# A change to a kernel

A Trainium2 kernel in Tile for eight cores. Each change is traced through the code before it is run; then its result is given, and at the end why.

## The inputs

From the reference program:

~~~python
kernel_name = 'mk_decoder_preln_d1_seqx_r8_e352e4'
_drawn_inputs = setup_float32
~~~

## The kernel

This version passes the check below.

~~~python
from concourse import mybir
import concourse.bass as bass
AF = mybir.ActivationFunctionType
ALU = mybir.AluOpType
BF = mybir.dt.bfloat16
F32 = mybir.dt.float32
U32 = mybir.dt.uint32
RANKS = ("core_a", "core_b", "hbm")
NEG = -1.0e30
EPS = 1e-5
def input_shard_spec():
    return {"x": (RANKS, None, None), "ctx_1024": (RANKS, None, None)}
def kernel(tc, ins, outs):
    nc = tc.nc
    PE, ACT, DVE, POOL = nc.tensor, nc.scalar, nc.vector, nc.gpsimd
    PSUM = bass.MemoryType.PSUM
    out = outs[0]
    G = 2
    NB = 4
    xin = ins["x"][:, :, :].rearrange("b s d -> (b s) d")
    cin = ins["ctx_1024"][:, :, :].rearrange("b s d -> (b s) d")
    cst = tc.tile_pool(name="cst", bufs=1)
    wk = tc.tile_pool(name="wk", bufs=1)
    pacc = tc.tile_pool(name="pacc", bufs=1, space=PSUM)
    pS = tc.tile_pool(name="pS", bufs=4, space=PSUM)
    pW = tc.tile_pool(name="pW", bufs=1, space=PSUM)
    pM = tc.tile_pool(name="pM", bufs=2, space=PSUM)
    with cst as cst, wk as wk, pacc as pacc, pS as pS, pM as pM, pW as pW:
        ACT.preload_act_table_set("natural_log_exp_and_others")
        def W(name, shape=(128, 128)):
            return cst.tile(list(shape), BF, name=name)
        BQ, BK, BV, BO, BQ2, BK2, BV2, BO2, BG = range(9)
        brow = W("brow", (128, 9 * 128))
        x_sb = [W(f"x{g}", (128, 2, 128)) for g in range(G)]
        c_sb = W("c", (128, G, 2, 128))
        xr = W("xr", (128, G, 2, 128))
        def ldw(eng, name, key):
            t = W(name)
            eng.dma_start(out=t[:], in_=ins[key][:, :])
            return t
        def ldb(eng, k, key, n=128):
            eng.dma_start(out=brow[0:1, k * 128:k * 128 + n], in_=ins[key][0:n].unsqueeze(0))
        def nosync(inst, prev, why):
            tc.add_manual_dep(inst.ins, prev.ins.name, mybir.DependencyInfo(
                mybir.DependencyClass.NoSync, mybir.DependencyReason.DATA), reason=why)
        bc = W("bc", (128, 6))
        bcf = cst.tile([128, 6], F32, name="bcf")
        def ldc(eng, k, key):
            eng.dma_start(out=bc[:, k:k + 1], in_=ins[key][:].unsqueeze(1))
        sp = nc.sync
        sp.dma_start(out=x_sb[0][:], in_=xin[0:256, :].rearrange("(q p) d -> p q d", q=2))
        wq = ldw(sp, "wq", "L0_attn_Wq")
        wkk = ldw(sp, "wkk", "L0_attn_Wk")
        sp.dma_start(out=x_sb[1][:], in_=xin[256:512, :].rearrange("(q p) d -> p q d", q=2))
        wv = ldw(sp, "wv", "L0_attn_Wv")
        sp.dma_start(out=c_sb[:].rearrange("p g q d -> p (g q) d"), in_=cin.rearrange("(k p) d -> p k d", p=128))
        wk2 = ldw(sp, "wk2", "L0_xattn_Wk")
        wv2 = ldw(sp, "wv2", "L0_xattn_Wv")
        wq2 = ldw(sp, "wq2", "L0_xattn_Wq")
        wo2 = ldw(sp, "wo2", "L0_xattn_Wo")
        sp.dma_start(out=xr[:].rearrange("p g q d -> p g (q d)"), in_=xin.rearrange("(g p q) d -> p g (q d)", g=G, q=2))
        wo = ldw(sp, "wo", "L0_attn_Wo")
        ldb(sp, BO, "L0_attn_bo")
        sw = POOL
        ident = W("ident")
        DVE.memset(ident[:], 1.0)
        POOL.affine_select(out=ident[:], in_=ident[:], compare_op=ALU.is_equal, fill=0.0, base=0,
                           pattern=[[-1, 128]], channel_multiplier=1)
        m16 = cst.tile([128, 16], F32, name="m16")
        DVE.memset(m16[:], 1.0)
        POOL.affine_select(out=m16[:], in_=m16[:], compare_op=ALU.is_ge, fill=0.0, base=0,
                           pattern=[[-8, 16]], channel_multiplier=1)
        POOL.affine_select(out=m16[:], in_=m16[:], compare_op=ALU.is_ge, fill=0.0, base=7,
                           pattern=[[8, 16]], channel_multiplier=-1)
        cm = W("cm", (128, 2, 64))
        DVE.memset(cm[:], 0.0)
        pl_last = POOL.affine_select(out=cm[0:64], in_=cm[0:64], compare_op=ALU.is_ge, fill=NEG, base=0,
                                     pattern=[[0, 2], [-1, 64]], channel_multiplier=1)
        with tc.issue_after(pl_last.ins):
            ldc(sw, 0, "L0_attn_bq")
            ldc(sw, 1, "L0_attn_bk")
            rel = W("rel", (64, 8))
            sw.dma_start(out=rel[:], in_=ins["L0_attn_rel_key"][192:256, :])
            ldc(sw, 2, "L0_attn_bv")
            ldc(sw, 3, "L0_xattn_bk")
            ldc(sw, 4, "L0_xattn_bq")
            ldc(sw, 5, "L0_xattn_bv")
            ldb(sw, BO2, "L0_xattn_bo")
            w1 = W("w1", (128, 4, 128))
            sw.dma_start(out=w1[:], in_=ins["L0_ffn_W1"][:, :, :].rearrange("e r d -> (e r) d").rearrange("(c p) d -> p c d", p=128))
            wg = W("wg", (8, 128))
            sw.dma_start(out=wg[:], in_=ins["L0_ffn_Wg"][:, :])
            ldb(sw, BG, "L0_ffn_bg", 8)
            w2 = W("w2", (128, 8, 64))
            sw.dma_start(out=w2[:], in_=ins["L0_ffn_W2"][:, :, :].rearrange("e d r -> d e r"))
            iota8 = cst.tile([128, 8], F32, name="iota8")
            pl_last = POOL.iota(iota8[:], pattern=[[1, 8]], base=0, channel_multiplier=0, allow_small_or_imprecise_dtypes=True)
        e0 = W("e0", (128, 256))
        DVE.memset(e0[:], 0.0)
        DVE.memset(e0[0:1, :], 1.0)
        ones = W("ones", (128, 256))
        DVE.memset(ones[:], 1.0)
        mhalf = cst.tile([128, 2], F32, name="mhalf")
        DVE.memset(mhalf[:], -0.5)
        epsb = cst.tile([128, 1], F32, name="epsb")
        DVE.memset(epsb[:], EPS)
        m4 = cst.tile([128, 4], F32, name="m4")
        DVE.tensor_reduce(m4[:], m16[:].rearrange("p (t h) -> p h t", t=4), mybir.AxisListType.X, ALU.add)
        mask4 = W("mask4", (128, 4, 256))
        for h in range(4):
            DVE.tensor_scalar(mask4[:, h, :], ones[:], m4[:, h:h + 1], None, ALU.mult)
        vb = [[W(f"vb{a}{g}", (128, NB, 2, 4, 9)) for g in range(G)] for a in range(2)]
        for a in range(2):
            for g in range(G):
                DVE.memset(vb[a][g][:, :, :, :, 8:9], 1.0)
        rr = W("rr", (128, 192))
        DVE.memset(rr[:, 128:192], 0.0)
        relr = W("relr", (64, 2, 2, 2, 4, 8))
        DVE.memset(relr[:], 0.0)
        wps = pW.tile([128, 512], F32, name="wps")
        def warm(n, after=None, cols=128):
            for _ in range(n):
                i = PE.matmul(wps[:, 0:cols], e0[:, 0:128], ones[:, 0:cols], start=True, stop=True, skip_group_check=True)
                if after is not None:
                    nosync(i, after, "fills an idle gap")
        def build_rr(prev):
            for u in range(2):
                nosync(DVE.tensor_copy(relr[:, u, :, u, :, :], rel[:].unsqueeze(1).unsqueeze(1).broadcast_to([64, 2, 4, 8])),
                       prev, "rel lands later")
            nosync(DVE.tensor_copy(bcf[:, 0:2], bc[:, 0:2]), prev, "lands later")
            t = pM.tile([128, 512], F32, name="m")
            for u in range(2):
                PE.matmul(t[:, u * 64:(u + 1) * 64], relr[:, u].rearrange("p w u h d -> p (w u h d)"), ident[0:64, 0:64],
                          start=True, stop=True, skip_group_check=True)
            DVE.tensor_copy(rr[:, 0:128], t[:, 0:128])
        def tpose(dst, srcs, eng, view=None, add=None):
            n = len(srcs)
            w = srcs[0].shape[0]
            ps = pM.tile([128, 1024], BF, name="m")
            for k, s in enumerate(srcs):
                PE.transpose(ps[:, k * w:(k + 1) * w], s, ident[0:w, 0:w])
            src = ps[:, 0:n * w]
            if view is not None:
                src = view(src)
            if add is not None:
                DVE.tensor_scalar(dst, src, add, None, ALU.add)
            elif eng is ACT:
                ACT.copy(dst, src)
            else:
                DVE.tensor_copy(dst, src)
        def bias_lhs(k):
            return brow[0:1, k * 128:(k + 1) * 128]
        acc_t = pacc.tile([128, G, 2, 128], F32, name="acc")
        acc = [acc_t[:, g] for g in range(G)]
        def ln(src, g, tag):
            st = wk.tile([128, 2, 6], F32, name=f"st{tag}{g}")
            mv = wk.tile([128, 2, 2], F32, name=f"mv{tag}{g}")
            rs = wk.tile([128, 2], F32, name=f"rs{tag}{g}")
            xn = wk.tile([128, 2, 128], BF, name=f"xn{tag}{g}")
            for q in range(2):
                DVE.bn_stats(st[:, q, :], src[:, q, :])
            for q in range(2):
                DVE.bn_aggr(mv[:, q, :], st[:, q, :])
            if tag == "c":
                POOL.tensor_scalar(rs[:], mv[:, :, 1], EPS, None, ALU.add)
                POOL.tensor_tensor(rs[:], rs[:], mhalf[:], ALU.pow)
            else:
                ACT.activation(rs[:], mv[:, :, 1], AF.Ln, bias=epsb[:, 0:1])
                ACT.activation(rs[:], rs[:], AF.Exp, scale=-0.5)
            for q in range(2):
                LASTX[0] = DVE.tensor_scalar(xn[:, q, :], src[:, q, :], mv[:, q, 0:1], rs[:, q:q + 1], ALU.subtract, ALU.mult)
            return xn
        LASTX = [None]
        def tp_x(xn, g, tag):
            xt = wk.tile([128, 256], BF, name=f"xt{tag}{g}")
            tpose(xt[:], [xn[:, 0, :], xn[:, 1, :]], DVE)
            return xt[:]
        def k_proj(a, g, lhsT, srcT, bk):
            ps = pM.tile([128, 512], F32, name="m")
            PE.matmul(ps[:, 0:256], lhsT, srcT, start=True, stop=True)
            kt = wk.tile([128, NB, 64], BF, name=f"kt{a}{g}")
            ACT.activation(kt[:].rearrange("p b j -> p (b j)"), ps[:, 0:256], AF.Identity, bias=bcf[:, bk:bk + 1])
            return kt
        def v_proj(a, g, wmat, srcT):
            ps = pM.tile([128, 512], F32, name="m")
            for b in range(NB):
                for u in range(2):
                    PE.matmul(ps[u * 64:(u + 1) * 64, b * 64:(b + 1) * 64], srcT[:, b * 64:(b + 1) * 64],
                              wmat.rearrange("k (w u n) -> k w u n", w=2, u=2)[:, :, u, :], start=True,
                              stop=True, tile_position=(0, u * 64), skip_group_check=True)
            ACT.copy(vb[a][g][:, :, :, :, 0:8], ps[:, 0:256].rearrange("p (b w h d) -> p b w h d", b=NB, w=2, d=8))
        def q_proj(a, g, lhsT, srcT, bq):
            ps = pM.tile([128, 512], F32, name="m")
            PE.matmul(ps[:, 0:256], lhsT, srcT, start=True, stop=True)
            qs = wk.tile([128, 256], BF, name=f"qs{a}{g}")
            DVE.tensor_scalar(qs[:], ps[:, 0:256], bcf[:, bq:bq + 1], None, ALU.add)
            qm = wk.tile([128, 4, 256], BF, name=f"qm{a}{g}")
            DVE.tensor_tensor(qm[:], qs[:].unsqueeze(1).broadcast_to([128, 4, 256]), mask4[:], ALU.mult)
            return qm
        def new_pt(a, g):
            return wk.tile([128, 2, 4, NB, 64], BF, name=f"pt{a}{g}")
        def s2_mask(ih):
            ss = []
            for w in range(2):
                s = pS.tile([128, 4, NB, 32], F32, name="s")
                ss.append(s)
                PE.matmul(s[:].rearrange("p h b i -> p (h b) i"), cm[:].rearrange("p u j -> p (u j)"),
                          ident[:, ih * 32:(ih + 1) * 32].unsqueeze(1).broadcast_to([128, 16, 32]), start=True, stop=False, skip_group_check=True)
            return ss
        def s2_qk(ss, ih, qm, kt):
            for b in range(NB):
                c0 = b * 64 + ih * 32
                for w in range(2):
                    for u in range(2):
                        r0 = (w * 2 + u) * 32
                        PE.matmul(ss[w][u * 64:(u + 1) * 64, :, b, :], kt[r0:r0 + 32, b, :], qm[r0:r0 + 32, :, c0:c0 + 32],
                                  start=False, stop=False, tile_position=(r0, u * 64), skip_group_check=True)
        def s2_bias(ss, ih, qm, pt):
            for ii in range(32):
                i = ih * 32 + ii
                for w in range(2):
                    PE.matmul(ss[w][:, :, :, ii], rr[w * 64:(w + 1) * 64, 63 - i:191 - i],
                              qm[w * 64:(w + 1) * 64].rearrange("p h (b i) -> p h b i", b=NB)[:, :, :, i],
                              start=False, stop=(ii == 31), tile_position=(w * 64, 0), skip_group_check=True)
            for w in range(2):
                ACT.activation(pt[:, w, :, :, ih * 32:(ih + 1) * 32], ss[w][:], AF.Exp, scale=8 ** -0.5)
        def s5(bp, qm, kt, pt):
            qv = qm[:].rearrange("p h (q b i) -> p h b q i", q=2, b=NB)
            ss = [pS.tile([128, 4, 2, 64], F32, name="s") for w in range(2)]
            for x in range(2):
                for w in range(2):
                    for u in range(2):
                        r0 = (w * 2 + u) * 32
                        PE.matmul(ss[w][u * 64:(u + 1) * 64, :, x, :], kt[r0:r0 + 32, bp * 2 + x, :], qv[r0:r0 + 32, :, bp * 2 + x],
                                  start=True, stop=True, tile_position=(r0, u * 64), skip_group_check=True)
            for w in range(2):
                LAST[0] = ACT.activation(pt[:, w, :, bp * 2:bp * 2 + 2, :], ss[w][:], AF.Exp)
        LAST = [None]
        def av(a, g, pt):
            o = [pS.tile([128, 512], F32, name="s") for u in range(2)]
            for w in range(2):
                for b in range(NB):
                    for h in range(4):
                        for u in range(2):
                            bp, xx = b // 2, b % 2
                            c0 = ((bp * 2 + w) * 4 + h) * 9
                            PE.matmul(o[u][xx * 64:(xx + 1) * 64, c0:c0 + 9],
                                      pt[u * 64:(u + 1) * 64, w, h, b, :], vb[a][g][u * 64:(u + 1) * 64, b, w, h, :],
                                      start=True, stop=True, tile_position=(u * 64, xx * 64), skip_group_check=True)
            rz = wk.tile([128, 2, 4, 4], F32, name=f"rz{a}{g}")
            on = wk.tile([128, 4, 2, 4, 8], BF, name=f"on{a}{g}")
            for u in range(2):
                ov = o[u][:, 0:144].rearrange("p (k h n) -> p k h n", n=9, h=4)
                DVE.reciprocal(rz[:, u], ov[:, :, :, 8])
                DVE.tensor_tensor(on[:, :, u], ov[:, :, :, 0:8], rz[:, u].unsqueeze(3).broadcast_to([128, 4, 4, 8]), ALU.mult)
            return on
        def tp_o(a, g, on):
            ot = wk.tile([128, 256], BF, name=f"ot{a}{g}")
            ov2 = on[:].rearrange("p (bp w) u h d -> p bp (w u h d)", bp=2)
            bv = bcf[:, 2 + 3 * a:3 + 3 * a]
            if a == 0:
                tpose(ot[:], [ov2[:, 0, :], ov2[:, 1, :]], DVE, add=bv)
                return ot[:].rearrange("d (p q) -> d q p", q=2)
            tpose(ot[:].rearrange("d (q b i) -> d b q i", q=2, b=NB), [ov2[:, 0, :], ov2[:, 1, :]], DVE,
                  view=lambda s: s.rearrange("d (b q i) -> d b q i", q=2, b=NB), add=bv)
            return ot[:].rearrange("d (q p) -> d q p", q=2)
        def w_o(g, lhs, wo_):
            for q in range(2):
                PE.matmul(acc[g][:, q, :], lhs[:, q, :], wo_, start=False, stop=True, skip_group_check=True)
        def init_acc():
            PE.matmul(acc_t[:].rearrange("p g q d -> p (g q d)"), ident[:], xr[:].rearrange("p g q d -> p (g q d)"), start=True, stop=False, skip_group_check=True)
            PE.matmul(acc_t[:].rearrange("p g q d -> p (g q) d"), e0[0:1, 0:128], bias_lhs(BO).unsqueeze(1).broadcast_to([1, 4, 128]), start=False, stop=True, skip_group_check=True)
        def bias_o2(g):
            PE.matmul(acc[g], e0[0:1, 0:128], bias_lhs(BO2).unsqueeze(1).broadcast_to([1, 2, 128]), start=False, stop=True, skip_group_check=True)
        def tp_c(g):
            ct = wk.tile([128, 256], BF, name=f"ct{g}")
            tpose(ct[:], [c_sb[:, g, 0, :], c_sb[:, g, 1, :]], DVE)
            return ct[:]
        def late(inst):
            tc.add_manual_dep(inst.ins, LAST[0].ins.name, mybir.DependencyInfo(
                mybir.DependencyClass.NoSync, mybir.DependencyReason.DATA), reason="one table switch")
        def logits(g, xt):
            lg = pM.tile([128, 512], F32, name="m")
            for q in range(2):
                PE.matmul(lg[:, q * 8:q * 8 + 8], xt[:, q * 128:(q + 1) * 128], wgt[:], start=True, stop=False, skip_group_check=True)
                PE.matmul(lg[:, q * 8:q * 8 + 8], e0[0:1, 0:128], brow[0:1, BG * 128:BG * 128 + 8], start=False, stop=True, skip_group_check=True)
            ls = wk.tile([128, 2, 8], F32, name=f"ls{g}")
            DVE.tensor_copy(ls[:].rearrange("p q e -> p (q e)"), lg[:, 0:16])
            m8 = wk.tile([128, 2, 8], F32, name=f"m8{g}")
            ix = wk.tile([128, 2, 8], U32, name=f"ix{g}")
            for q in range(2):
                DVE.max(m8[:, q, :], ls[:, q, :])
            for q in range(2):
                DVE.max_index(ix[:, q, :], m8[:, q, :], ls[:, q, :])
            df = wk.tile([128, 2], F32, name=f"df{g}")
            DVE.tensor_tensor(df[:], m8[:, :, 0], m8[:, :, 1], ALU.subtract)
            th = wk.tile([128, 2], F32, name=f"th{g}")
            late(ACT.activation(th[:], df[:], AF.Tanh, scale=0.5))
            ixf = wk.tile([128, 2, 2], F32, name=f"ixf{g}")
            DVE.tensor_copy(ixf[:], ix[:, :, 0:2])
            eq = wk.tile([128, 4, 8], F32, name=f"eq{g}")
            DVE.tensor_tensor(eq[:], iota8[:].unsqueeze(1).broadcast_to([128, 4, 8]),
                              ixf[:].rearrange("p q k -> p (q k)").unsqueeze(2).broadcast_to([128, 4, 8]), ALU.is_equal)
            gw = wk.tile([128, 2, 2], F32, name=f"gw{g}")
            DVE.tensor_scalar(gw[:, :, 0], th[:], 1.0, None, ALU.add)
            DVE.tensor_scalar(gw[:, :, 1], th[:], -1.0, 1.0, ALU.mult, ALU.add)
            DVE.tensor_tensor(eq[:], eq[:], gw[:].rearrange("p q k -> p (q k)").unsqueeze(2).broadcast_to([128, 4, 8]), ALU.mult)
            gt = wk.tile([128, 2, 8], BF, name=f"gt{g}")
            eqv = eq[:].rearrange("p (q k) e -> p q k e", q=2)
            DVE.tensor_tensor(gt[:], eqv[:, :, 0, :], eqv[:, :, 1, :], ALU.add)
            return gt
        def hidden(g, xt):
            hs = wk.tile([128, 4, 256], BF, name=f"hs{g}")
            for ch in range(2):
                h = pS.tile([128, 512], F32, name="s")
                for k in range(2):
                    PE.matmul(h[:, k * 256:(k + 1) * 256], w1t[:, ch * 2 + k, :], xt[:], start=True, stop=True, skip_group_check=True)
                late(ACT.activation(hs[:, ch * 2:ch * 2 + 2, :].rearrange("p c t -> p (c t)"), h[:], AF.Gelu))
            return hs
        def gated(g, hs, gt):
            hg = wk.tile([128, 4, 256], BF, name=f"hg{g}")
            for ch in range(2):
                gp = pS.tile([128, 512], F32, name="s")
                for k in range(2):
                    for q in range(2):
                        c0 = k * 256 + q * 128
                        e = (ch * 2 + k) * 2
                        for z in range(2):
                            PE.matmul(gp[z * 64:(z + 1) * 64, c0:c0 + 128], gt[:, q, e + z:e + z + 1].broadcast_to([128, 64]), ident[:],
                                      start=True, stop=True, tile_position=(0, z * 64), skip_group_check=True)
                DVE.tensor_tensor(hg[:, ch * 2:ch * 2 + 2, :].rearrange("p c t -> p (c t)"),
                                  hs[:, ch * 2:ch * 2 + 2, :].rearrange("p c t -> p (c t)"), gp[:], ALU.mult)
            return hg
        def w_2(g, hg, c):
            for q in range(2):
                PE.matmul(acc[g][:, q, :], hg[:, c, q * 128:(q + 1) * 128], w2t[:, c, :], start=False, stop=(c == 3), skip_group_check=True)
        def send(g):
            ACT.copy(res[g][:], acc[g])
            incs.append(cc.remote_dma_broadcast_einops(every[g][:].rearrange("p r q d -> p r (q d)"), res[g][:].rearrange("p q d -> p (q d)"),
                                                       remote_sem=cc.sems[g], repeat="R p f -> S p R f"))
        res = [wk.tile([128, 2, 128], BF, name=f"res{g}") for g in range(G)]
        every = [wk.tile([128, 8, 2, 128], BF, name=f"every{g}") for g in range(G)]
        incs = []
        PEE = mybir.EngineType.PE
        with tc.collective(replica_groups=[list(range(8))], shared_outs=[e[:] for e in every], sems=G) as cc, \
                tc.manual_schedule(engines={PEE}):
            warm(18, cols=256)
            xn = [ln(x_sb[g], g, "a") for g in range(G)]
            xa = tp_x(xn[0], 0, "a")
            build_rr(LASTX[0])
            warm(8)
            qA = q_proj(0, 0, wq[:], xa, 0)
            kA = k_proj(0, 0, wkk[:], xa, 1)
            xb = tp_x(xn[1], 1, "a")
            v_proj(0, 0, wv[:], xa)
            warm(8)
            m0 = s2_mask(0)
            s2_qk(m0, 0, qA, kA)
            qB = q_proj(0, 1, wq[:], xb, 0)
            pA = new_pt(0, 0)
            s2_bias(m0, 0, qA, pA)
            m1 = s2_mask(1)
            s2_qk(m1, 1, qA, kA)
            kB = k_proj(0, 1, wkk[:], xb, 1)
            v_proj(0, 1, wv[:], xb)
            s2_bias(m1, 1, qA, pA)
            DVE.tensor_copy(bcf[:, 2:6], bc[:, 2:6])
            wx = W("wx", (128, 4, 128))
            tpose(wx[:].rearrange("p a b -> p (a b)"), [wk2[:], wv2[:], wq2[:], wo2[:]], DVE)
            m0 = s2_mask(0)
            s2_qk(m0, 0, qB, kB)
            onA = av(0, 0, pA)
            pB = new_pt(0, 1)
            s2_bias(m0, 0, qB, pB)
            init_acc()
            otA = tp_o(0, 0, onA)
            cA = tp_c(0)
            w_o(0, otA, wo[:])
            xnA = ln(acc[0], 0, "b")
            m1 = s2_mask(1)
            s2_qk(m1, 1, qB, kB)
            s2_bias(m1, 1, qB, pB)
            kA = k_proj(1, 0, wx[:, 0, :], cA, 3)
            v_proj(1, 0, wx[:, 1, :], cA)
            xa = tp_x(xnA, 0, "b")
            bias_o2(0)
            cB = tp_c(1)
            qA = q_proj(1, 0, wx[:, 2, :], xa, 4)
            onB = av(0, 1, pB)
            kB = k_proj(1, 1, wx[:, 0, :], cB, 3)
            pA = new_pt(1, 0)
            s5(0, qA, kA, pA)
            otB = tp_o(0, 1, onB)
            s5(1, qA, kA, pA)
            w_o(1, otB, wo[:])
            xnB = ln(acc[1], 1, "b")
            v_proj(1, 1, wx[:, 1, :], cB)
            w1t = W("w1t", (128, 4, 128))
            tpose(w1t[:].rearrange("p a b -> p (a b)"), [w1[:, c, :] for c in range(4)], ACT)
            w2t = W("w2t", (128, 4, 128))
            tpose(w2t[:].rearrange("p a b -> p (a b)"), [w2[:].rearrange("p e r -> p (e r)")[:, c * 128:(c + 1) * 128] for c in range(4)], ACT)
            wgt = W("wgt", (128, 8))
            tpose(wgt[:], [wg[:]], ACT)
            onA = av(1, 0, pA)
            xb = tp_x(xnB, 1, "b")
            bias_o2(1)
            qB = q_proj(1, 1, wx[:, 2, :], xb, 4)
            otA = tp_o(1, 0, onA)
            w_o(0, otA, wx[:, 3, :])
            xnA = ln(acc[0], 0, "c")
            warm(6)
            pB = new_pt(1, 1)
            s5(0, qB, kB, pB)
            s5(1, qB, kB, pB)
            pl = ACT.preload_act_table_set("gelu_and_others")
            late(pl)
            LAST[0] = pl
            warm(8)
            xa = tp_x(xnA, 0, "c")
            warm(4)
            gtA = logits(0, xa)
            hA = hidden(0, xa)
            onB = av(1, 1, pB)
            warm(8)
            otB = tp_o(1, 1, onB)
            warm(4)
            w_o(1, otB, wx[:, 3, :])
            xnB = ln(acc[1], 1, "c")
            hgA = gated(0, hA, gtA)
            for c in range(4):
                w_2(0, hgA, c)
            send(0)
            warm(10)
            xb = tp_x(xnB, 1, "c")
            warm(4)
            gtB = logits(1, xb)
            hB = hidden(1, xb)
            warm(16)
            hgB = gated(1, hB, gtB)
            for c in range(4):
                w_2(1, hgB, c)
            send(1)
            for g in range(G):
                cc.wait_inc(cc.sems[g], incs[g], acquire=[every[g][:]])
                nc.sync.dma_start(
                    out=out[:, :, :].rearrange("b s d -> (b s) d").rearrange("(r g p q) d -> g p r (q d)", r=8, g=G, q=2)[g],
                    in_=every[g][:].rearrange("p r q d -> p r (q d)"))
~~~

## The check

Each version is built for the chip and then run in the instruction-level simulator with its race detector on. The run must end, and the outputs must be finite and agree with the reference within bounds. A version can fail by a data race, a semaphore race, a deadlock, NaN or inf, wrong values, a read of memory that it has not written, or a refusal by the build. The simulator fills memory that was never written with NaN and refuses most reads of bytes that still belong to an earlier tile. Tile gives a tile its slot at its first write; tiles of one tag take their slots in the order in which the code first writes them, while other ready work may be reordered; a deadlock over slots is found when the kernel is built. The race detector takes semaphore waits and drains, with what follows from them, as order. Queue order serves between TensorE's matmuls and transposes, except in the row-tile case below; on another engine it does not order a compute instruction's write after an earlier compute instruction's read, whatever the distance. It also counts as data races, when nothing orders them, two engines on one PSUM bank and 32-partition quadrant, reads included; two matmuls from different row tiles of one tiling mode into one bank and quadrant; and two Pool instructions in which different Q7 cores both read or both write the same 16 partitions, the cores being counted from each operand's start partition. A wait on an engine's compute instruction covers its earlier compute instructions. Most reads of SBUF or PSUM bytes last written under another tensor's name are refused, padding included.

## Change 1, to the kernel above

~~~diff
--- before.py
+++ after.py
@@ -51,8 +51,10 @@
         sp.dma_start(out=x_sb[0][:], in_=xin[0:256, :].rearrange("(q p) d -> p q d", q=2))
         wq = ldw(sp, "wq", "L0_attn_Wq")
         wkk = ldw(sp, "wkk", "L0_attn_Wk")
+        ldc(sp, 0, "L0_attn_bq")
         sp.dma_start(out=x_sb[1][:], in_=xin[256:512, :].rearrange("(q p) d -> p q d", q=2))
         wv = ldw(sp, "wv", "L0_attn_Wv")
+        ldc(sp, 1, "L0_attn_bk")
         sp.dma_start(out=c_sb[:].rearrange("p g q d -> p (g q) d"), in_=cin.rearrange("(k p) d -> p k d", p=128))
         wk2 = ldw(sp, "wk2", "L0_xattn_Wk")
         wv2 = ldw(sp, "wv2", "L0_xattn_Wv")
@@ -77,8 +79,6 @@
         pl_last = POOL.affine_select(out=cm[0:64], in_=cm[0:64], compare_op=ALU.is_ge, fill=NEG, base=0,
                                      pattern=[[0, 2], [-1, 64]], channel_multiplier=1)
         with tc.issue_after(pl_last.ins):
-            ldc(sw, 0, "L0_attn_bq")
-            ldc(sw, 1, "L0_attn_bk")
             rel = W("rel", (64, 8))
             sw.dma_start(out=rel[:], in_=ins["L0_attn_rel_key"][192:256, :])
             ldc(sw, 2, "L0_attn_bv")
@@ -334,7 +334,7 @@
         def w_2(g, hg, c):
             for q in range(2):
                 PE.matmul(acc[g][:, q, :], hg[:, c, q * 128:(q + 1) * 128], w2t[:, c, :], start=False, stop=(c == 3), skip_group_check=True)
-        def send(g):
+        def send(g, cc):
             ACT.copy(res[g][:], acc[g])
             incs.append(cc.remote_dma_broadcast_einops(every[g][:].rearrange("p r q d -> p r (q d)"), res[g][:].rearrange("p q d -> p (q d)"),
                                                        remote_sem=cc.sems[g], repeat="R p f -> S p R f"))
@@ -342,27 +342,26 @@
         every = [wk.tile([128, 8, 2, 128], BF, name=f"every{g}") for g in range(G)]
         incs = []
         PEE = mybir.EngineType.PE
-        with tc.collective(replica_groups=[list(range(8))], shared_outs=[e[:] for e in every], sems=G) as cc, \
-                tc.manual_schedule(engines={PEE}):
-            warm(18, cols=256)
+        with tc.manual_schedule(engines={PEE}):
+            warm(13, cols=256)
             xn = [ln(x_sb[g], g, "a") for g in range(G)]
             xa = tp_x(xn[0], 0, "a")
-            build_rr(LASTX[0])
-            warm(8)
+            warm(3)
             qA = q_proj(0, 0, wq[:], xa, 0)
             kA = k_proj(0, 0, wkk[:], xa, 1)
+            v_proj(0, 0, wv[:], xa)
             xb = tp_x(xn[1], 1, "a")
-            v_proj(0, 0, wv[:], xa)
-            warm(8)
+            build_rr(LASTX[0])
             m0 = s2_mask(0)
+            init_acc()
+            qB = q_proj(0, 1, wq[:], xb, 0)
+            kB = k_proj(0, 1, wkk[:], xb, 1)
+            v_proj(0, 1, wv[:], xb)
             s2_qk(m0, 0, qA, kA)
-            qB = q_proj(0, 1, wq[:], xb, 0)
             pA = new_pt(0, 0)
             s2_bias(m0, 0, qA, pA)
             m1 = s2_mask(1)
             s2_qk(m1, 1, qA, kA)
-            kB = k_proj(0, 1, wkk[:], xb, 1)
-            v_proj(0, 1, wv[:], xb)
             s2_bias(m1, 1, qA, pA)
             DVE.tensor_copy(bcf[:, 2:6], bc[:, 2:6])
             wx = W("wx", (128, 4, 128))
@@ -372,7 +371,6 @@
             onA = av(0, 0, pA)
             pB = new_pt(0, 1)
             s2_bias(m0, 0, qB, pB)
-            init_acc()
             otA = tp_o(0, 0, onA)
             cA = tp_c(0)
             w_o(0, otA, wo[:])
@@ -426,22 +424,23 @@
             warm(4)
             w_o(1, otB, wx[:, 3, :])
             xnB = ln(acc[1], 1, "c")
-            hgA = gated(0, hA, gtA)
-            for c in range(4):
-                w_2(0, hgA, c)
-            send(0)
-            warm(10)
-            xb = tp_x(xnB, 1, "c")
-            warm(4)
-            gtB = logits(1, xb)
-            hB = hidden(1, xb)
-            warm(16)
-            hgB = gated(1, hB, gtB)
-            for c in range(4):
-                w_2(1, hgB, c)
-            send(1)
-            for g in range(G):
-                cc.wait_inc(cc.sems[g], incs[g], acquire=[every[g][:]])
-                nc.sync.dma_start(
-                    out=out[:, :, :].rearrange("b s d -> (b s) d").rearrange("(r g p q) d -> g p r (q d)", r=8, g=G, q=2)[g],
-                    in_=every[g][:].rearrange("p r q d -> p r (q d)"))
+            with tc.collective(replica_groups=[list(range(8))], shared_outs=[e[:] for e in every], sems=G) as cc:
+                hgA = gated(0, hA, gtA)
+                for c in range(4):
+                    w_2(0, hgA, c)
+                send(0, cc)
+                warm(10)
+                xb = tp_x(xnB, 1, "c")
+                warm(4)
+                gtB = logits(1, xb)
+                hB = hidden(1, xb)
+                warm(16)
+                hgB = gated(1, hB, gtB)
+                for c in range(4):
+                    w_2(1, hgB, c)
+                send(1, cc)
+                for g in range(G):
+                    cc.wait_inc(cc.sems[g], incs[g], acquire=[every[g][:]])
+                    nc.sync.dma_start(
+                        out=out[:, :, :].rearrange("b s d -> (b s) d").rearrange("(r g p q) d -> g p r (q d)", r=8, g=G, q=2)[g],
+                        in_=every[g][:].rearrange("p r q d -> p r (q d)"))
~~~

### Trace

1. The diff, hunk by hunk.
   - Hunk 1 adds `ldc(sp, 0, "L0_attn_bq")` and `ldc(sp, 1, "L0_attn_bk")` on the sync queue. They write `bc[:, 0:1]` and `bc[:, 1:2]`, bf16, 128 partitions.
   - Hunk 2 removes the same two loads from the Pool queue, inside `tc.issue_after(pl_last.ins)`.
   - Hunk 3 gives `send` a parameter `cc`.
   - Hunk 4 takes the collective out of the outer `with`, changes warm counts (18 to 13, 8 to 3, two of 8 dropped), moves `build_rr(LASTX[0])` after `q_proj`, `k_proj`, `v_proj` and `tp_x(xn[1])`, and moves `init_acc()`, `qB`, `kB` and the second `v_proj` up behind `s2_mask(0)`. It touches PSUM tags "m" (2 slots) and "s" (4 slots), `acc_t`, `bcf`, `rr` and `relr`.
   - Hunk 5 removes the old `init_acc()`.
   - Hunk 6 wraps the tail in `tc.collective(...) as cc` and passes `cc` to `send`.

2. The loads of hunks 1 and 2. `ldc` writes `bc[:, k:k + 1]` from `ins[key][:].unsqueeze(1)`, a [128,1] source into a [128,1] destination. Both dtypes are unchanged from the Pool form unless the DMA casts. The Trainium skill's page on DMA says a cast during DMA needs the Pool queue. `_drawn_inputs = setup_float32` raises the question whether these inputs are fp32 in memory. The sync queue already loads `x_sb`, `wq` and the bias row `ldb(sp, BO, "L0_attn_bo")` into bf16 tiles with the same kind of `dma_start`, and that version passes. So the `ins` arrays loaded there reach the core as bf16. For `L0_attn_bq` itself the dtype is not printed, but `L0_attn_bo` is a bias of the same block and goes by sync. No fault is shown here.

3. Who reads those bytes? `bc` is read by `DVE.tensor_copy(bcf[:, 0:2], bc[:, 0:2])` inside `build_rr`, and by `DVE.tensor_copy(bcf[:, 2:6], bc[:, 2:6])` later. Both follow the loads in the code, so Tile inserts the waits. `bc` is sound.

4. Now `bcf`. It is made by `bcf = cst.tile([128, 6], F32, name="bcf")`, and the `tile()` call writes nothing. Its writers in the whole file are two: the copy of columns 0:2 in `build_rr`, and the copy of columns 2:6 after `s2_bias(m1, 1, qA, pA)`. No memset touches it. Its readers are `q_proj` with `bcf[:, bq:bq + 1]`, `k_proj` with `bias=bcf[:, bk:bk + 1]`, and `tp_o` with columns 2 and 5.

5. Order before the change: `xa = tp_x(...)`, `build_rr(LASTX[0])`, `warm(8)`, `qA = q_proj(0, 0, wq[:], xa, 0)`, `kA = k_proj(0, 0, wkk[:], xa, 1)`. Columns 0 and 1 were written ahead of both reads.

6. Order after it: `xa = tp_x(...)`, `warm(3)`, `qA = q_proj(0, 0, wq[:], xa, 0)`, `kA = k_proj(0, 0, wkk[:], xa, 1)`, `v_proj(0, 0, ...)`, `xb = tp_x(...)`, `build_rr(LASTX[0])`. So `DVE.tensor_scalar(qs[:], ps[:, 0:256], bcf[:, 0:1], None, ALU.add)` stands in the program before any write of `bcf`. `k_proj`'s `ACT.activation(..., bias=bcf[:, 1:2])` does too.

7. Could something move the write ahead of the read? Tile takes dependencies from the traced access history: a read depends on earlier traced writes, and a later write on earlier reads. With `q_proj` traced first, the copy in `build_rr` becomes a write after a read and waits for the two reads. The `nosync` edge on that copy goes to `LASTX[0]`, the last `tensor_scalar` of `ln(x_sb[1], 1, "a")`; it only holds the copy back. `manual_schedule` lists only the PE engine and says nothing of DVE. Did the new `ldc(sp, ...)` lines write `bcf` directly? They write `bc`, a bf16 tile under another name. No line closes the suspicion.

8. Numbers for the first read: 128 partitions, 4 bytes each, at column 0 of a tile whose 24 bytes per partition have no writer yet. `bcf` is a bufs=1 tile under its own tag in `cst`, which receives its slot at its first write, and that write is traced later. Either the bytes have no tile data when read, or they are fresh NaN. Both are a read of unwritten memory; the second project, `qB`, comes after `build_rr` and would be fine.

9. The remaining moves. `init_acc()` now stands early. Its first matmul carries `start=True` over all 2 KiB of `acc_t`, before `w_o(0, otA, wo[:])`, so the group still opens ahead of its additions. Between it and `w_o` only other banks are written (tags "s" and "m"), so no other `first_mm` clears its bits. `xr` and `brow` BO are traced loads; the PE stalls until they land, which costs time only.

10. The "s" slots: `s2_mask(0)` takes two, `s2_mask(1)` two more, and `s2_bias` frees the first pair by its `Exp` reads. The "m" slots: qA, kA, v, xb, the `build_rr` tile, qB, kB and v in turn, each with a single consumer that needs no later PE work. `s2_qk(m0, ...)` follows the mask group in PE order, and `rr` is written by `build_rr` before `s2_bias` reads it. PSUM totals 1 + 4 + 1 + 2 = 8 banks, as before. No cycle appears.

11. The tail. `send(0, cc)` binds the inner `cc`, and `every`, `res` and `incs` exist before it. The `wait_inc` acquire still precedes each output DMA. How the builder treats a collective opened inside `manual_schedule` is not printed; no visible line makes it fail.

12. Weighing. The read of `bcf[:, 0:1]` and `bcf[:, 1:2]` ahead of their only writer holds on every schedule, since the traced order itself puts the write after. It is met at the first projection, long before the tail. NaN in the outputs would be only its consequence. The forecast is a failure by a read of memory never written.

Verdict before the run: it reads memory that it has not written, or goes out of bounds (chance of passing: 3 in 100).

### Result

The version read memory that it had not written, or went out of bounds.

~~~text
concourse.bass_interp.WorkerFailure: Worker process crashed during simulation: 1 (exit code 1), 2 (exit code 1), 3 (exit code 1), 4 (exit code 1), 5 (exit code 1), 6 (exit code 1), 7 (exit code 1), 8 (exit code 1)
Worker 1 raised RuntimeError: Attempt to read data for sbuf tensor bcf_119 (id: 12) accessed memory that's uninitialized
(The other workers' errors are in this exception's `raised`, and on stderr.)
~~~

## Trying a fix

Step 6 found it: the message's `bcf` is the tile whose columns 0 and 1 `q_proj(0, 0, ...)` and `k_proj(0, 0, ...)` read before the copy inside the moved `build_rr(LASTX[0])`. A repair must trace that copy ahead of both, leaving the late `build_rr` in place.

~~~diff
--- before.py
+++ after.py
@@ -128,5 +128,4 @@
                 nosync(DVE.tensor_copy(relr[:, u, :, u, :, :], rel[:].unsqueeze(1).unsqueeze(1).broadcast_to([64, 2, 4, 8])),
                        prev, "rel lands later")
-            nosync(DVE.tensor_copy(bcf[:, 0:2], bc[:, 0:2]), prev, "lands later")
             t = pM.tile([128, 512], F32, name="m")
             for u in range(2):
@@ -347,4 +346,5 @@
             xn = [ln(x_sb[g], g, "a") for g in range(G)]
             xa = tp_x(xn[0], 0, "a")
+            nosync(DVE.tensor_copy(bcf[:, 0:2], bc[:, 0:2]), LASTX[0], "lands later")
             warm(3)
             qA = q_proj(0, 0, wq[:], xa, 0)
~~~

The copy of columns 0:2 is now traced after the two loads of `bc` and before all four first projections, so each read waits for it. `LASTX[0]` already holds the last instruction of the second `ln`, so the edge points backwards and makes no cycle. No tile or slot is added. The remaining risk is the collective opened inside `manual_schedule`, whose handling no printed line settles and which the crash may have hidden. Chance of passing: 85 in 100.

The patched version passed the check.

The run confirms that the reads of `bcf` were the fault and that nothing behind them fails the check; the patched version was not run on a chip. The patch cures the fault: the first projections now depend on the copy, and the copy on the two loads of `bc`. It keeps the rest of `build_rr` late and gives up only the later place of the copy. The collective opened inside `manual_schedule` passes too.

## Why change 1 failed

The rule is the check's: a version can fail by a read of memory that it has not written. Outside a run-time loop, Tile orders a read only after writes traced before it, so a writer traced later cannot serve it. In the passing kernel the call of `build_rr`, standing above both first projections, protected these lines.

By the code's order a chip would add whatever SBUF held there to the first group's queries and keys (not run).

The trace in hindsight. The forecast was right. Steps 4 to 6 decided it, and step 7 rightly shut the way out through the `nosync` edge.

Step 1 is false in "two of 8 dropped": the diff removes two `warm(8)` lines, but one of them is the one replaced by `warm(3)`, so only one is dropped outright. Nothing in the verdict rests on it.

Step 10 is false in "qA, kA, v, xb, the `build_rr` tile, qB, kB and v in turn": the list omits the first tile of tag "m", taken by `tp_x(xn[0], 0, "a")`, so nine are taken up to the second group's `v_proj`, not the eight listed. Two slots with one consumer each still form no cycle.

Step 2 rested on the unprinted dtype of `L0_attn_bq`, and step 11 left open a collective opened inside `manual_schedule`. The patched version keeps both and passes, so neither fails the check.

To carry over. When a helper call is moved later past other work, list every tile the helper writes, including small bias copies unrelated to its name, and check that no reader of those bytes now comes first in program order.
